# A change to a kernel

A Trainium2 kernel in Tile. Each change is traced through the code before it is run; then its result is given, and at the end why.

## The inputs

From the reference program:

~~~python
kernel_name = 'mk_flamingo_gated_d4_seqx_r8_5b54b5'
~~~

The reference program's inputs, by name, type and shape:

~~~text
x: float32 [32, 128, 128]
ctx_2048: float32 [32, 128, 256]
itok_Bx1_68_817: int32 [32, 1]
mask_BxS2_ik0: int32 [32, 128]
mask_BxS2_if0: int32 [32, 128]
g_xattn: float32 [4]
g_ffn: float32 [4]
L0_xattn_b: float32 [128]
L0_ffn_w1_w: float32 [512, 128]
L0_ffn_w1_s: float32 [512]
L0_ffn_w2_w: float32 [512, 128]
L0_ffn_w2_s: float32 [512]
L0_ffn_h1_w: float32 [512, 512]
L0_ffn_h1_s: float32 [512]
L0_ffn_h2_w: float32 [512, 512]
L0_ffn_h2_s: float32 [512]
L0_ffn_w3_w: float32 [128, 512]
L0_ffn_w3_s: float32 [128]
L1_xattn_w_qkv: float32 [384, 128]
L1_xattn_w_proj: float32 [128, 128]
L1_xattn_b_proj: float32 [128]
L1_ffn_g1: float32 [128]
L1_ffn_g2: float32 [128]
L1_ffn_w_down: float32 [128, 64]
L1_ffn_wq: float32 [64, 64]
L1_ffn_wk: float32 [64, 64]
L1_ffn_wv: float32 [64, 64]
L1_ffn_w_up: float32 [64, 128]
L1_ffn_router_w: float32 [128, 8]
L1_ffn_w1: float32 [8, 128, 256]
L1_ffn_w2: float32 [8, 256, 128]
L1_ffn_w3: float32 [8, 128, 256]
L2_xattn_b: float32 [1]
L2_ffn_gamma: float32 [128]
L2_ffn_beta: float32 [128]
L2_ffn_Wg: float32 [8, 128]
L2_ffn_bg: float32 [8]
L2_ffn_W1: float32 [8, 512, 128]
L2_ffn_b1: float32 [8, 512]
L2_ffn_W2: float32 [8, 128, 512]
L2_ffn_b2: float32 [8, 128]
L3_xattn_W_in: float32 [128, 128]
L3_xattn_b_in: float32 [128]
L3_xattn_g_res: float32 [128]
L3_xattn_g_init: float32 [256]
L3_ffn_w_gate: float32 [512, 128]
L3_ffn_w_up: float32 [512, 128]
L3_ffn_w_down: float32 [128, 512]
~~~

## The kernel

This version passes the check below. Parts that the changes do not touch are left out, as marked.

~~~python
import math
from contextlib import ExitStack
from itertools import chain
import ml_dtypes
import numpy as np
import concourse.bass as bass
import concourse.tile as tile
from concourse import mybir
from concourse._compat import with_exitstack
F32 = mybir.dt.float32
F32R = mybir.dt.float32r
BF = mybir.dt.bfloat16
I32 = mybir.dt.int32
AF = mybir.ActivationFunctionType
ALU = mybir.AluOpType
AX = mybir.AxisListType
PSUM = bass.MemoryType.PSUM
# ... lines 18 to 25 stand in the diff
        self.at, self.n = {}, 0
        for name, w in widths.items():
            self.at[name] = (self.n, w)
            self.n += w
    def __call__(self, t, name, parts=slice(None)):
        a, w = self.at[name]
# ... lines 32 to 50 stand in the diff
    ctx: ExitStack,
    tc: tile.TileContext,
    x: bass.AP,
    ctx_kT: bass.AP,
    ctx_all: bass.AP,
    seq_len: bass.AP,
    mask: bass.AP,
    patch_lens: bass.AP,
    cst_d: bass.AP,
    cbf_d: bass.AP,
    col_d: bass.AP,
# ... lines 62 to 72 stand in the diff
    B = x.shape[0]
    NG = B // NB
    cp = ctx.enter_context(tc.tile_pool(name="const", bufs=1))
    row = cp.tile([P, ROW.n], F32, name="row")
    nc.sync.dma_start(out=row, in_=row_d.partition_broadcast(P))
    seq_i = cp.tile([P, B], I32, name="seq_i")
    nc.sync.dma_start(out=seq_i, in_=seq_len.partition_broadcast(P))
    cst = cp.tile([P, CST.n], F32, name="cst")
    nc.sync.dma_start(out=cst, in_=cst_d)
    col = cp.tile([P, COL.n], F32, name="col")
    nc.sync.dma_start(out=col, in_=col_d)
    cbf = cp.tile([P, CBF.n], BF, name="cbf")
    nc.sync.dma_start(out=cbf, in_=cbf_d)
    dram = ctx.enter_context(tc.tile_pool(name="stacks", bufs=1, space=DRAM))
    xs = []
# ... lines 88 to 92 left out
    def load_weights(stack, cols, src, names, label):
        wp = stack.enter_context(tc.tile_pool(name=label, bufs=1))
        t = wp.tile([P, cols.n], F32, name=label)
        for name in names:
            nc.sync.dma_start(out=cols(t, name), in_=cols(src, name))
        return t
# ... lines 99 to 106 left out
    ident = CST(cst, "ident")
    ones = CST(cst, "ones")
    ident_b = CBF(cbf, "ident")
    ones_b = CBF(cbf, "ones")
    iota_p = CST(cst, "iota_p")
# ... lines 112 to 114 left out
    gates = cp.tile([P, 8], F32, name="gates")
# ... lines 116 to 126 left out
    def split3(hi, mid, lo, src, scratch):
        nc.vector.tensor_copy(hi, src)
        nc.vector.tensor_tensor(scratch, src, hi, ALU.subtract)
        nc.vector.tensor_copy(mid, scratch)
        nc.vector.tensor_tensor(lo, scratch, mid, ALU.subtract)
    bias_rows = {}
    with tc.tile_pool(name="prep", bufs=1) as pp, tc.tile_pool(name="prep_ps", bufs=2, space=PSUM) as ppp:
        for name, bias in (("bias0", bias0), ("bias2", bias2)):
            parts = pp.tile([P, 3, B], BF, tag=f"parts_{name}", name=f"parts_{name}")
            rest = pp.tile([P, B], F32, tag="rest", name=f"rest_{name}")
            split3(parts[:, 0], parts[:, 1], parts[:, 2], bias, rest)
            tp = ppp.tile([3 * B, P], BF, tag="tp", name=f"tp_{name}")
# ... lines 139 to 144 left out
    def rpow(pool, ss, n, eps=EPS):
# ... lines 146 to 149 left out
    def bc(a, n=D):
        return a[:, :, None].to_broadcast([a.shape[0], a.shape[1], n])
# ... lines 152 to 157 left out
    def layernorm(pool, a, tag="y", bufs=None, halves=False):
        s = pool.tile([P, NB], F32, tag="st", name="s")
        nc.vector.tensor_reduce(s, a, AX.X, ALU.add)
        nc.vector.tensor_scalar(s, s, -1.0 / D, None, ALU.mult)
        xc = pool.tile([P, NB, D], F32, tag="scr", name="xc")
        nc.vector.tensor_tensor(xc, a, bc(s), ALU.add)
        r = rms_scale(pool, xc)
        y = pool.tile([P, NB, D], F32, tag=tag, name="y", bufs=bufs)
        if halves:
            for e in range(2):
                nc.vector.tensor_tensor(
                    y[:, :, 64 * e : 64 * (e + 1)].rearrange("p b (h d) -> p b h d", d=8),
                    xc.rearrange("p b (h e d) -> p e b h d", e=2, d=8)[:, e],
                    r[:, :, None, None].to_broadcast([P, NB, 8, 8]), ALU.mult,
                )
        else:
            nc.vector.tensor_tensor(y, xc, bc(r), ALU.mult)
        return y
    def transposed(psum, a, n=D, bufs=None):
        tp = psum.tile([P, NB, P], F32, tag="tp", name="tp", bufs=bufs)
        for b in range(NB):
            nc.tensor.transpose(tp[:n, b, :], a[:, b, :], ident)
        return tp[:n]
    def flat(a):
        return a.rearrange("p b s -> p (b s)")
    def add_gated(xg, i, res):
        nc.vector.scalar_tensor_tensor(flat(xg), flat(res), gates[:, i : i + 1], flat(xg), ALU.mult, ALU.add)
# ... lines 185 to 194 left out
        rest = pool.tile([P, NB * P], F32, tag="rest", name="rest", bufs=1)[:n]
# ... lines 196 to 216 left out
        def __init__(self, pool, psum, avs, H, d, n_keys, bias=None):
            self.pool, self.psum, self.avs, self.bias = pool, psum, avs, bias
            self.H, self.halves = H, max(1, d // 8)
            self.d = d // self.halves
            self.blocks = 4 * self.halves
            self.slots, self.ahead = {}, {}
            for n in ["q"] + [f"k{i}" for i in range(n_keys)]:
                tiles = []
                for i in range(self.N):
                    t = pool.tile([P, self.blocks, NB, P], BF, name=f"stack_{n}{i}", bufs=1)
                    eng = nc.vector if i % 2 == 0 else nc.gpsimd
                    rows = t.rearrange("p m b k -> p (m b k)")
                    eng.memset(rows, 0.0)
                    if n == "q" and bias:
                        eng.memset(rows[64:96], 1.0)
                    if n != "q":
                        eng.memset(rows[96:99], 1.0)
                    tiles.append(t)
                self.slots[n] = [0, tiles]
# ... lines 236 to 266 left out
        def __init__(self):
            self.todo, self.last, self.afters, self.place = [], None, [], [[], []]
        def run(self, parts, before, after):
            for weights, products in parts:
                self.todo.append([weights, products, None])
                self.turn(self.AHEAD)
                next(before, None)
            self.todo[-1][2] = after
            for _ in before:
                pass
# ... lines 277 to 306 left out
    def attention(r, g, q, keys, values, o, following=None, causal=False):
        pool, psum = r.pool, r.psum
# ... lines 309 to 311 left out
        loaded = r.ahead
# ... lines 313 to 326 left out
        def unit(u):
            state = {}
            def maxima(bp):
# ... lines 330 to 359 left out
                if bp == 1:
# ... lines 361 to 363 left out
                    rest = pool.tile([P, 16], F32, tag="mrest", name="mrest")
                    split3(negp[:, 0], negp[:, 1], negp[:, 2], whole, rest)
                    to_place.append(lambda: placed(negp, dq))
            def placed(negp, dq):
                tp = psum.tile([48, P], BF, tag="tp", name="tpn")
                nc.tensor.transpose(tp, negp.rearrange("p c x -> p (c x)"), ident_b)
                rows = pool.tile([48, P], BF, tag="mrows", name="mrows")
                nc.vector.tensor_copy(rows, tp)
                first = 4 * (r.halves - 1)
# ... lines 373 to 375 left out
            def weights(bp):
# ... lines 377 to 391 left out
            def products(bp):
# ... lines 393 to 405 left out
                nc.scalar.copy(flat(ot), av)
                to_finish.append(lambda: normalized(ot))
            def normalized(ot):
                tp = psum.tile([P, NB, 4, 32], F32, tag="tp", name="tpo")
                for b in range(NB):
                    nc.tensor.transpose(tp[:, b].rearrange("p s r -> p (s r)"), ot[:, b, :], ident)
                rd = pool.tile([P, NB, 4], F32, tag="rd", name="rd")
                nc.vector.reciprocal(rd, tp[:, :, :, dv])
                nc.vector.tensor_tensor(
                    o[:, :, 4 * u * dv : 4 * (u + 1) * dv].rearrange("p b (h d) -> p b h d", h=4),
                    tp[:, :, :, 0:dv], rd[:, :, :, None].to_broadcast([P, NB, 4, dv]), ALU.mult,
                )
            return maxima, weights, products
        for u in range(n_units):
            maxima, weights, products = unit(u)
# ... lines 421 to 494 stand in the diff
        pipe = Pipe()
        for g in range(NG):
            pipe.run(attend(g), before(g + 1) if g + 1 < NG else iter(()), lambda g=g: after(g))
        pipe.drain()
    def following(at, g, keys):
        return (lambda: (at[g + 1][0], keys(g + 1))) if g + 1 < NG else None
    def attention_pools(stack, name):
        pool = stack.enter_context(tc.tile_pool(name=name, bufs=2))
        stack.enter_context(nc.allow_low_precision(reason="exact parts"))
        psum = stack.enter_context(tc.tile_pool(name=f"{name}_ps", bufs=2, space=PSUM))
        avs = []
        for i in range(2):
            av = psum.tile([P, 512], F32, name=f"av{i}", bufs=1)
            nc.vector.memset(av, 0.0)
            avs.append(av)
# ... lines 510 to 512 left out
        psum = stack.enter_context(tc.tile_pool(name=f"{name}_ps", bufs=2, space=PSUM))
# ... lines 514 to 521 left out
    with ExitStack() as stack:
        pool, psum, avs = attention_pools(stack, "a0")
        stacks = Stacks(pool, psum, avs, 16, 8, 1, "bias0")
        at0 = {}
        def before(g):
# ... lines 527 to 529 left out
            yield
            q = parts_of(pool, flat(transposed(psum, y)), 16, f"q0_{g}", True, 8 ** -0.5)
            k = parts_of(pool, kT, 16, f"k0_{g}", False)
            ctx_keys.append(k)
# ... lines 534 to 537 left out
            q, k, va, o = at0[g]
            return attention(stacks, g, q, [k], [va], o, following(at0, g, lambda n: [at0[n][1]]))
        def after(g):
            add_gated(xs[g], 0, at0.pop(g)[-1])
            yield
# ... lines 543 to 548 stand in the diff
        def first(g):
            y = layernorm(pool, xs[g])
            xT = pool.tile([P, NB * P], F32, tag="xT", name="xT")
            nc.vector.tensor_copy(xT, flat(transposed(psum, y)))
            return xT
        after = first(0)
        for g in range(NG):
            xT = after
            after = first(g + 1) if g + 1 < NG else None
            h = pool.tile([P, 4, 512], F32, tag="h", name="h", bufs=4)
            for f in range(4):
                fs = slice(f * P, (f + 1) * P)
                p1 = psum.tile([P, 512], F32, tag="h", name="p1", bufs=4)
                nc.tensor.matmul(p1, lhsT=W0(w0, "w1")[:, fs], rhs=xT, start=True, stop=True)
                p2 = psum.tile([P, 512], F32, tag="h", name="p2", bufs=4)
                nc.tensor.matmul(p2, lhsT=W0(w0, "w2")[:, fs], rhs=xT, start=True, stop=True)
                sil = pool.tile([P, 512], F32, tag="sil", name="sil")
# ... lines 566 to 569 left out
            for wt, sc in ((h1, "h1s"), (h2, "h2s")):
                hn = pool.tile([P, 4, 512], F32, tag="h", name="hn", bufs=4)
                for f in range(4):
                    ph = psum.tile([P, 512], F32, tag="h", name="ph", bufs=4)
                    for c in range(4):
                        nc.tensor.matmul(
                            ph, lhsT=wt[:, c, f * P : (f + 1) * P], rhs=h[:, c, :], start=c == 0, stop=c == 3
# ... lines 577 to 586 left out
    with ExitStack() as stack:
        pool, psum, avs = attention_pools(stack, "a1")
# ... lines 589 to 591 left out
        def before(g):
            y = layernorm(pool, xs[g], bufs=1)
            yield
            xT = pool.tile([P, NB, P], F32, tag="xT", name="xT", bufs=1)
            nc.scalar.copy(xT, transposed(psum, y))
            yield
            pq = psum.tile([P, NB, P], F32, tag="tp", name="pq")
            nc.tensor.matmul(flat(pq), lhsT=qkv[:, 0:128], rhs=flat(xT), start=True, stop=True)
            q = parts_of(pool, flat(pq), 16, f"q1_{g}", True, 8 ** -0.5)
            pk = psum.tile([P, NB, P], F32, tag="tp", name="pk")
# ... lines 602 to 604 left out
            pv = psum.tile([P, NB, D], F32, tag="tp", name="pv")
# ... lines 606 to 614 left out
        def after(g):
            o = at1.pop(g)[-1]
            oT = pool.tile([P, NB, P], F32, tag="oT", name="oT", bufs=1)
            nc.scalar.copy(oT, transposed(psum, o))
            yield
            po = psum.tile([P, NB, D], F32, tag="tp", name="po")
            for b in range(NB):
                nc.tensor.matmul(po[:, b, :], lhsT=oT[:, b, :], rhs=WA(wa, "proj"), start=True, stop=False)
                nc.tensor.matmul(
                    po[:, b, :], lhsT=ones_row, rhs=ROW(row, "b_proj", slice(0, 1)), start=False, stop=True
                )
# ... lines 626 to 635 stand in the diff
            at1f = {}
            def before(g):
                y = layernorm(pool, xs[g], bufs=3)
                yield
                h = pool.tile([P, NB, D], F32, tag="scr", name="h")
                nc.vector.tensor_tensor(h, y, bc(rms_scale(pool, y)), ALU.mult)
                yield
                hT = pool.tile([P, NB, P], F32, tag="scr", name="hT")
                nc.scalar.mul(hT, transposed(psum, h), COL(col, "g1"))
                pc = psum.tile([P, NB, P], F32, tag="tp", name="pc")
                nc.tensor.matmul(flat(pc)[0:64], lhsT=WA(wa, "down"), rhs=flat(hT), start=True, stop=True)
                cT = pool.tile([64, NB, P], F32, tag="cT", name="cT", bufs=1)
                nc.scalar.copy(cT, pc[0:64])
                yield
# ... lines 650 to 653 left out
                        pr = psum.tile([P, NB, P], F32, tag="tp", name="pr")[0:64]
# ... lines 655 to 666 left out
                pv = psum.tile([P, NB, P], F32, tag="tp", name="pv")
# ... lines 668 to 674 left out
            def attend(g):
                q, k, va, o, _ = at1f[g]
                return attention(stacks, g, q, [k], [va], o, following(at1f, g, lambda n: [at1f[n][1]]), causal=True)
            def after(g):
                _, _, _, o, y = at1f.pop(g)
                oT = pool.tile([64, NB, P], F32, tag="oT", name="oT", bufs=1)
                nc.scalar.copy(oT, transposed(psum, o, 64))
                po = psum.tile([P, NB, D], F32, tag="tp", name="po")
                for b in range(NB):
                    nc.tensor.matmul(
                        po[:, b, :], lhsT=oT[:, b, :], rhs=WA(wa, "up", slice(0, 64)), start=True, stop=True
                    )
                x1 = pool.tile([P, NB, D], F32, tag="x1", name="x1", bufs=1)
# ... lines 688 to 739 stand in the diff
                va = augmented(pool, values_of(pool, g), 8, 16, "va", nc.gpsimd.tensor_copy)
                o = pool.tile([P, NB, D], F32, tag="o", name="o", bufs=3)
                at2[g] = q, va, o
            def attend(g):
                q, va, o = at2[g]
                return attention(stacks, g, q, [ctx_keys[g]], [va], o, following(at2, g, lambda n: [ctx_keys[n]]))
            def after(g):
# ... lines 747 to 755 stand in the diff
                pl = psum.tile([P, NB, 8], F32, tag="tp", name="pl")
                for b in range(NB):
                    nc.tensor.matmul(pl[:, b, :], lhsT=fT[:, b, :], rhs=wg, start=True, stop=False)
# ... lines 759 to 801 stand in the diff
        psum = stack.enter_context(tc.tile_pool(name="x3_ps", bufs=2, space=PSUM))
        lens = pool.tile([P, B], F32, tag="lens", name="lens", bufs=1)
        nc.vector.tensor_copy(lens, lens_i)
        pe = psum.tile([P, B], F32, tag="cnt", name="pe", bufs=1)
        nc.tensor.matmul(pe, lhsT=CST(cst, "tri"), rhs=lens, start=True, stop=True)
        ends = pool.tile([P, B], F32, tag="ends", name="ends", bufs=1)
        nc.vector.tensor_scalar(ends, pe, -1.0, None, ALU.add)
        wrap = pool.tile([P, B], F32, tag="wrap", name="wrap", bufs=1)
        nc.vector.tensor_scalar(wrap, ends, 0.0, float(P), ALU.is_lt, ALU.mult)
        nc.vector.tensor_tensor(ends, ends, wrap, ALU.add)
        cnt = psum.tile([P, B], F32, tag="cnt", name="cnt", bufs=1)
        for g in range(NG):
            hot = pool.tile([P, NB, P], BF, tag="hot", name="hot")
            nc.vector.tensor_tensor(
                hot,
                CST(cst, "iota_s")[:, None, :].to_broadcast([P, NB, P]),
                bc(ends[:, g * NB : (g + 1) * NB], P),
                ALU.is_equal,
            )
            for b in range(NB):
                at = g * NB + b
# ... lines 823 to 830 stand in the diff
            nc.gpsimd.tensor_tensor(sq[:, :, 0, :], ck, ck, ALU.mult)
            v = values_of(pool, g)
            nc.gpsimd.tensor_tensor(sq[:, :, 1, :], v, v, ALU.mult)
            ss = pool.tile([P, NB], F32, tag="st", name="ss2")
            nc.vector.tensor_reduce(ss, sq, AX.XY, ALU.add)
            r = rpow(pool, ss, 2 * D)
            u = pool.tile([P, NB, D], F32, tag="u", name="u")
            nc.vector.tensor_tensor(u, ck, bc(r), ALU.mult)
            nc.gpsimd.tensor_tensor(
                u, u, ROW(row, "g_init")[:, None, :].to_broadcast([P, NB, D]), ALU.mult
            )
            pd = psum.tile([P, NB, D], F32, tag="a", name="pd")
            nc.tensor.matmul(flat(pd), lhsT=CST(cst, "decay"), rhs=flat(u), start=True, stop=True)
            dep = pool.tile([P, NB, D], F32, tag="dep", name="dep")
            nc.scalar.copy(dep, pd)
            pg = psum.tile([P, NB, P], F32, tag="a", name="pg")
            for b in range(NB):
                at = g * NB + b
                nc.tensor.matmul(
                    pg[:, b, :], lhsT=bound[:, at : at + 1].to_broadcast([P, P]), rhs=CBF(cbf, "tri"),
                    start=True, stop=True,
                )
# ... lines 853 to 858 stand in the diff
            hT = pool.tile([P, NB, P], F32, tag="hT", name="hT")
            nc.scalar.mul(hT, transposed(psum, h), COL(col, "g_res"))
            po = psum.tile([P, NB, D], F32, tag="y", name="po")
            for b in range(NB):
                nc.tensor.matmul(po[:, b, :], lhsT=hT[:, b, :], rhs=W3(w3, "w_in"), start=True, stop=False)
                nc.tensor.matmul(po[:, b, :], lhsT=pick[:, b, :], rhs=dep[:, b, :], start=False, stop=False)
                nc.tensor.matmul(
                    po[:, b, :], lhsT=ones_row, rhs=ROW(row, "b_in", slice(0, 1)), start=False, stop=True
                )
            add_gated(xs[g], 3, po)
    with ExitStack() as stack:
        stack.enter_context(nc.allow_low_precision(reason="small integers, exact in bfloat16"))
        pool, psum = mlp_pools(stack, "f3")
        names = ("gate", "up", "down")
# ... lines 873 to 907 left out
        def first(g):
            y = layernorm(pool, xs[g])
            q, inv = quantized(y, D, "x")
            tp = psum.tile([P, NB, P], BF, tag="tp", name="tpq")
            for b in range(NB):
                nc.tensor.transpose(tp[:, b, :], q[:, b, :], ident_b)
            qT = pool.tile([P, NB, P], BF, tag="qT", name="qT")
            nc.scalar.copy(qT, tp)
            fg = pool.tile([P, 2, NB], F32, tag="fg", name="fg")
            for i in range(2):
                nc.vector.tensor_scalar(fg[:, i, :], inv, winv[:, i : i + 1], None, ALU.mult)
            h = pool.tile([P, NB, 512], F32, tag="h", name="h")
            for b in range(NB):
                pg = psum.tile([P, 512], F32, tag="h", name="pg", bufs=4)
                nc.tensor.matmul(pg, lhsT=qT[:, b, :], rhs=wq["gate"], start=True, stop=True)
                pu = psum.tile([P, 512], F32, tag="h", name="pu", bufs=4)
                nc.tensor.matmul(pu, lhsT=qT[:, b, :], rhs=wq["up"], start=True, stop=True)
                sil = pool.tile([P, 512], F32, tag="sil", name="sil")
                nc.scalar.activation(sil, pg, AF.Silu, scale=fg[:, 0, b : b + 1])
                nc.vector.scalar_tensor_tensor(
                    h[:, b, :], pu, fg[:, 1, b : b + 1], sil, ALU.mult, ALU.mult
                )
            return h
        h = first(0)
        for g in range(NG):
            after = first(g + 1) if g + 1 < NG else None
# ... lines 934 to 936 left out
            for b in range(NB):
                tp = psum.tile([P, 4, P], BF, tag="tp", name="tph")
# ... lines 939 to 952 left out
def _constants():
    bf = ml_dtypes.bfloat16
    p = np.arange(P)
    r = p % 32
    tri = (p[:, None] <= p[None, :]).astype(np.float32)
    inv_freq = (1.0 / np.float32(10000.0) ** (np.arange(0, 4, 2, dtype=np.float32) / np.float32(4))).astype(np.float32)
    ang = p[None, :].astype(np.float32) * inv_freq[(p % 4) // 2][:, None]
    cos = np.cos(ang.astype(np.float64))
    sin = np.sin(ang.astype(np.float64)) * np.where(p % 2 == 0, -1.0, 1.0)[:, None]
    dt = -math.log(-math.expm1(-0.001))
    lag = p[None, :] - p[:, None]
    decay = np.where(lag >= 0, np.exp(-dt * np.maximum(lag, 0)), 0.0) * math.exp(-0.001)
    def same(a, n):
        return (a[:, None] == np.arange(n)[None, :]).astype(np.float32)
# ... lines 967 to 978 stand in the diff
    return cst, cbf
def _layout(i):
    f = np.float32
    def by_chunk(a):
        return a.reshape(-1, P, a.shape[1]).transpose(1, 0, 2).reshape(P, -1)
    def column(v):
        return v.reshape(-1, P).T
    def rows(a):
        return np.concatenate([a, np.zeros((P - a.shape[0], a.shape[1]), f)]) if a.shape[0] < P else a
    def swapped(w):
# ... lines 989 to 997 stand in the diff
    ])
    cst, cbf = _constants()
    ctx = i["ctx_2048"]
    return dict(
# ... lines 1002 to 1004 left out
        seq_len=i["itok_Bx1_68_817"].reshape(-1),
        mask=i["mask_BxS2_ik0"].T,
        patch_lens=i["mask_BxS2_if0"].T,
        cst=cst,
        cbf=cbf,
        col=pack(
            COL, s1=column(i["L0_ffn_w1_s"]), s2=column(i["L0_ffn_w2_s"]), h1s=column(i["L0_ffn_h1_s"]),
# ... lines 1012 to 1018 stand in the diff
            W0, w1=i["L0_ffn_w1_w"].T, w2=i["L0_ffn_w2_w"].T, h1=by_chunk(i["L0_ffn_h1_w"].T),
            h2=by_chunk(i["L0_ffn_h2_w"].T), w3=by_chunk(i["L0_ffn_w3_w"].T),
        ),
        wa=pack(
            WA, qkv=i["L1_xattn_w_qkv"].T, proj=i["L1_xattn_w_proj"].T, down=i["L1_ffn_w_down"],
# ... lines 1024 to 1043 stand in the diff
    from concourse.bass_utils import run_bass_kernel_spmd as _run
    nc = _bacc.Bacc("TRN2", target_bir_lowering=False, num_devices=1)
    arrays, args = {}, []
    for name, a in _layout({k: np.asarray(v) for k, v in inputs.items()}).items():
        a = np.ascontiguousarray(a)
        arrays[f"in_{name}_dram"] = a
        args.append(nc.dram_tensor(f"in_{name}_dram", a.shape, mybir.dt.from_np(a.dtype), kind="ExternalInput").ap())
    args.append(nc.dram_tensor("out_0_dram", inputs["x"].shape, F32, kind="ExternalOutput").ap())
# ... lines 1052 to 1055 left out
~~~

## The check

Each version is built for the chip and then run in the instruction-level simulator with its race detector on. The run must end, and the outputs must be finite and agree with the reference within bounds. A version can fail by a data race, a semaphore race, a deadlock, NaN or inf, wrong values, a read of memory that it has not written, or a refusal by the build. The simulator fills memory that was never written with NaN and refuses most reads of bytes that still belong to an earlier tile. Tile gives a tile its slot at its first write; tiles of one tag take their slots in the order in which the code first writes them, while other ready work may be reordered; a deadlock over slots is found when the kernel is built.

## Change 1, to the kernel above

~~~diff
--- before.py
+++ after.py
@@ -18,8 +18,13 @@
 DRAM = bass.MemoryType.DRAM
 P = 128
 NB = 4
+E = 8
+SLOTS = 512
+CAP = 4096
 D = 128
 EPS = 1e-5
+MORE = (2 * CAP - E) // SLOTS
+BLOCKS = E * CAP // SLOTS + MORE + 1
 MAGIC = 12582912.0
 class _Cols:
     def __init__(self, **widths):
@@ -32,19 +37,17 @@
         return t[parts, a : a + w]
 CST = _Cols(
     ident=128, cosq=128, sinq=128, cosk=128, sink=128, iota_s=128, decay=128, tri=128, ones=128,
-    iota_p=1, rev=8,
+    iota_p=1, rev=8, room=8,
 )
-CBF = _Cols(ident=128, ones=128, pick=32, causal=128, tri=128)
+CBF = _Cols(ident=128, ones=128, causal=128, tri=128)
 COL = _Cols(
-    s1=4, s2=4, h1s=4, h2s=4, w3s=1, g1=1, g2=1, gamma=1, beta=1, g_res=1, b=1, b1=32,
+    s1=4, s2=4, h1s=4, h2s=4, w3s=1, g1=1, g2=1, gamma=1, beta=1, g_res=1, b=1,
 )
 ROW = _Cols(g_init=128, b_proj=128, b_in=128, bg=8, gates=8, b=1)
 W0 = _Cols(w1=512, w2=512, h1=2048, h2=2048, w3=512)
-W1 = _Cols(
-    w1=2048, w3=2048, w2=2048,
-)
 WA = _Cols(qkv=384, proj=128, down=64, q=64, qs=64, k=64, ks=64, v=64, up=128, router=8)
-W2 = _Cols(w1=4096, w2=4096)
+E1 = _Cols(w1=256, w3=256, w2=256)
+E2 = _Cols(w1=512, w2=512, b1=4, b2=1)
 W3 = _Cols(w_in=128, gate=512, up=512, down=512)
 @with_exitstack
 def tile_flamingo_gated(
@@ -62,11 +65,10 @@
     row_d: bass.AP,
     w0_d: bass.AP,
     wa_d: bass.AP,
-    w1_d: bass.AP,
-    w2_d: bass.AP,
+    e1_d: bass.AP,
+    e2_d: bass.AP,
     w3_d: bass.AP,
     wg_d: bass.AP,
-    b2_d: bass.AP,
     out: bass.AP,
 ):
     nc = tc.nc
@@ -421,74 +423,177 @@
             for bp in range(2):
                 maxima(bp)
                 yield (lambda f=weights, bp=bp: f(bp)), (lambda f=products, bp=bp: f(bp))
-    def top2_gates(pool, logits, gate, eps):
-        def t(tag):
-            return pool.tile([P, NB, 8], F32, tag=tag, name=tag)
-        def s(tag):
-            return pool.tile([P, NB], F32, tag=tag, name=tag)
-        tt = nc.vector.tensor_tensor
-        nm, p, z = s("t_nm"), t("t_p"), s("t_z")
-        nc.vector.tensor_reduce(nm, logits, AX.X, ALU.max, negate=True)
-        tt(p, logits, bc(nm, 8), ALU.add)
-        nc.scalar.activation(p, p, AF.Exp)
-        nc.vector.tensor_reduce(z, p, AX.X, ALU.add)
-        nc.vector.reciprocal(z, z)
-        tt(p, p, bc(z, 8), ALU.mult)
-        rev = CST(cst, "rev")[:, None, :].to_broadcast([P, NB, 8])
-        sels, tops, left = [], [], p
-        for i in range(2):
-            m, sel, r = s(f"t_m{i}"), t(f"t_s{i}"), s("t_r")
-            nc.vector.tensor_reduce(m, left, AX.X, ALU.max)
-            tt(sel, left, bc(m, 8), ALU.is_equal)
-            tt(sel, sel, rev, ALU.mult)
-            nc.vector.tensor_reduce(r, sel, AX.X, ALU.max)
-            tt(sel, sel, bc(r, 8), ALU.is_equal)
-            if i == 0:
-                left = t("t_l")
-                nc.vector.scalar_tensor_tensor(flat(left), flat(sel), -4.0, flat(p), ALU.mult, ALU.add)
-            sels.append(sel)
-            tops.append(m)
-        den = s("t_d")
-        tt(den, tops[0], tops[1], ALU.add)
-        if eps:
-            nc.vector.tensor_scalar(den, den, eps, None, ALU.add)
-        nc.vector.reciprocal(den, den)
-        tt(sels[0], sels[0], sels[1], ALU.add)
-        tt(p, p, sels[0], ALU.mult)
-        tt(gate, p, bc(den, 8), ALU.mult)
-    def gate_rows(pool, psum, keep, gate, name):
-        parts = pool.tile([P, 3, NB * 8], BF, tag="gparts", name="gparts")
-        rest = pool.tile([P, NB * 8], F32, tag="grest", name="grest")
-        split3(parts[:, 0], parts[:, 1], parts[:, 2], flat(gate), rest)
-        tp = psum.tile([96, P], BF, tag="tp", name="tpg")
-        nc.tensor.transpose(tp, parts.rearrange("p a b -> p (a b)"), ident_b)
-        rows = keep.tile([96, P], BF, name=name)
-        nc.vector.tensor_copy(rows, tp)
-        return rows
-    def experts(pool, psum, xT, hidden, w2, n_f, rows):
-        y = psum.tile([P, NB * P], F32, tag="y", name="ye")
-        def first(e):
-            hid = hidden(e, xT)
-            pg = psum.tile([P, NB, P], F32, tag="gate", name="pg", bufs=1)
+    class Routes:
+        def __init__(self, keep, name):
+            self.name = name
+            self.slot = keep.tile([P, NG, 2, NB], I32, name=f"slot_{name}")
+            self.weight = keep.tile([P, NG, 2, NB], F32, name=f"weight_{name}")
+            self.total = keep.tile([P, E], BF, name=f"total_{name}")
+            nc.vector.memset(self.total, 0.0)
+            self.room = by_expert.pop()
+        def rows(self):
+            return self.room.rearrange("n p (c d) -> (n p c) d", d=D)
+        def apart(self, ins, what, reason):
+            key = f"{what}_{self.name}"
+            tc.declare_no_dep(ins.ins, group=key, reason=reason)
+            tc.add_to_no_dep_group(key, ins.ins)
+        def take(self, pool, psum, g, logits, rows, gate, eps):
+            def t(tag):
+                return pool.tile([P, NB, E], F32, tag=tag, name=tag)
+            def s(tag):
+                return pool.tile([P, NB], F32, tag=tag, name=tag)
+            tt = nc.vector.tensor_tensor
+            nm, p, z = s("t_nm"), t("t_p"), s("t_z")
+            nc.vector.tensor_reduce(nm, logits, AX.X, ALU.max, negate=True)
+            tt(p, logits, bc(nm, E), ALU.add)
+            nc.scalar.activation(p, p, AF.Exp)
+            nc.vector.tensor_reduce(z, p, AX.X, ALU.add)
+            nc.vector.reciprocal(z, z)
+            tt(p, p, bc(z, E), ALU.mult)
+            rev = CST(cst, "rev")[:, None, :].to_broadcast([P, NB, E])
+            sels = pool.tile([P, 2, NB, E], F32, tag="t_s", name="t_s")
+            tops = pool.tile([P, 2, NB], F32, tag="t_m", name="t_m")
+            left = p
+            for i in range(2):
+                sel, r = sels[:, i], s("t_r")
+                nc.vector.tensor_reduce(tops[:, i], left, AX.X, ALU.max)
+                tt(sel, left, bc(tops[:, i], E), ALU.is_equal)
+                tt(sel, sel, rev, ALU.mult)
+                nc.vector.tensor_reduce(r, sel, AX.X, ALU.max)
+                tt(sel, sel, bc(r, E), ALU.is_equal)
+                if i == 0:
+                    left = t("t_l")
+                    nc.vector.scalar_tensor_tensor(flat(left), flat(sel), -4.0, flat(p), ALU.mult, ALU.add)
+            mine = pool.tile([P, NB, E], BF, tag="t_mine", name="t_mine")
+            tt(mine, sels[:, 0], sels[:, 1], ALU.add)
+            before = pool.tile([P, NB, E], BF, tag="t_bef", name="t_bef")
+            nc.vector.tensor_copy(before[:, 0], self.total)
+            for b in range(1, NB):
+                tt(before[:, b], before[:, b - 1], mine[:, b - 1], ALU.add)
+            tt(self.total, before[:, NB - 1], mine[:, NB - 1], ALU.add)
+            pos = psum.tile([P, NB, E], F32, tag="tp", name="pos")
+            nc.tensor.matmul(flat(pos), lhsT=CBF(cbf, "tri"), rhs=flat(mine), start=True, stop=False)
+            nc.tensor.matmul(flat(pos), lhsT=ones_b, rhs=flat(before), start=False, stop=True)
+            at = t("t_at")
+            tt(at, pos, CST(cst, "room")[:, None, :].to_broadcast([P, NB, E]), ALU.add)
+            tt(sels, sels, at[:, None].to_broadcast([P, 2, NB, E]), ALU.mult)
+            slot = pool.tile([P, 2, NB], F32, tag="t_slot", name="t_slot")
+            nc.vector.tensor_reduce(slot, sels, AX.X, ALU.add)
+            nc.vector.tensor_copy(self.slot[:, g], slot)
             for b in range(NB):
-                at = 8 * b + e
-                nc.tensor.matmul(
-                    pg[:, b, :], lhsT=CBF(cbf, "pick", slice(0, 96))[:, at : at + 1].to_broadcast([96, P]), rhs=rows,
-                    start=True, stop=True,
+                for k in range(2):
+                    ins = nc.gpsimd.indirect_dma_start(
+                        out=self.rows(), out_offset=bass.IndirectOffsetOnAxis(ap=self.slot[:, g, k, b : b + 1], axis=0),
+                        in_=rows[:, b, :], in_offset=None,
+                    )
+                    self.apart(ins, "rows", "no two tokens share a slot")
+            den = s("t_d")
+            tt(den, tops[:, 0], tops[:, 1], ALU.add)
+            if eps:
+                nc.vector.tensor_scalar(den, den, eps, None, ALU.add)
+            nc.vector.reciprocal(den, den)
+            nc.vector.scalar_tensor_tensor(
+                self.weight[:, g], tops, gates[:, gate : gate + 1], den[:, None, :].to_broadcast([P, 2, NB]),
+                ALU.mult, ALU.mult,
+            )
+        def tables(self, pool, psum):
+            n = MORE
+            cnt = psum.tile([E, 1], F32, tag="tp", name="cnt")
+            nc.tensor.matmul(cnt, lhsT=self.total, rhs=ones_b[:, 0:1], start=True, stop=True)
+            nx = pool.tile([E, 1], F32, tag="nx", name="nx", bufs=1)
+            nc.vector.tensor_scalar(nx, cnt, 1.0 / SLOTS, 0.5 - 0.5 / SLOTS, ALU.mult, ALU.add)
+            nc.vector.tensor_scalar(nx, nx, MAGIC, -MAGIC, ALU.add, ALU.add)
+            nb = pool.tile([E, 1], BF, tag="nb", name="nb", bufs=1)
+            nc.vector.tensor_scalar(nb, nx, -1.0, 0.0, ALU.add, ALU.max)
+            pe = psum.tile([1, 2, E], F32, tag="tp", name="pe")
+            nc.tensor.matmul(pe[:, 0], lhsT=nb, rhs=CBF(cbf, "tri", slice(0, E))[:, 0:E], start=True, stop=True)
+            nc.tensor.matmul(pe[:, 1], lhsT=nb, rhs=ident_b[0:E, 0:E], start=True, stop=True)
+            ends = pool.tile([1, 2, E], F32, tag="ends", name="ends", bufs=1)
+            nc.vector.tensor_copy(ends, pe)
+            ge = pool.tile([1, n, E], F32, tag="ge", name="ge", bufs=1)
+            iota = CST(cst, "iota_s", slice(0, 1))[:, 0:n]
+            tt = nc.vector.tensor_tensor
+            tt(ge, bc(iota, E), ends[:, 0][:, None, :].to_broadcast([1, n, E]), ALU.is_ge)
+            row = pool.tile([1, 3, n], F32, tag="row", name="row", bufs=1)
+            nc.vector.tensor_reduce(row[:, 0], ge, AX.X, ALU.add)
+            tt(ge, ge, ends[:, 1][:, None, :].to_broadcast([1, n, E]), ALU.mult)
+            nc.vector.tensor_reduce(row[:, 1], ge, AX.X, ALU.add)
+            tt(row[:, 1], iota, row[:, 1], ALU.subtract)
+            nc.vector.tensor_scalar(row[:, 2], row[:, 0], float(CAP // SLOTS), 1.0, ALU.mult, ALU.add)
+            tt(row[:, 1], row[:, 1], row[:, 2], ALU.add)
+            nc.vector.tensor_scalar(row[:, 0], row[:, 0], float(E - 1), None, ALU.min)
+            table = pool.tile([1, 2, n], I32, tag="table", name="table", bufs=1)
+            nc.vector.tensor_copy(table, row[:, 0:2])
+            return table
+        def run(self, pool, psum, weights, cols, turned, hidden, n_f, finish):
+            def static(i):
+                return slice(i * (CAP // SLOTS), i * (CAP // SLOTS) + 1), slice(i, i + 1)
+            def dynamic(i):
+                vals = [
+                    nc.values_load(
+                        table[0:1, k, i : i + 1], engines=[mybir.EngineType.SP], min_val=0, max_val=top,
+                        skip_runtime_bounds_check_because="bounded where the table is made",
+                    )
+                    for k, top in ((1, BLOCKS - 1), (0, E - 1))
+                ]
+                return bass.ds(vals[0], 1), bass.ds(vals[1], 1)
+            def load(i):
+                block, e = static(i) if i < E else dynamic(i - E)
+                w = pool.tile([P, cols.n], F32, tag="w", name="w", bufs=3)
+                nc.sync.dma_start(out=w, in_=weights[e].rearrange("o p n -> (o p) n"))
+                xt = pool.tile([P, SLOTS // P, D], F32, tag="xt", name="xt", bufs=3)
+                ins = nc.sync.dma_start(
+                    out=xt.rearrange("p c d -> p (c d)"), in_=self.room[block].rearrange("o p n -> (o p) n")
                 )
-            nc.vector.tensor_tensor(hid, hid, flat(pg)[:, None, :].to_broadcast([P, n_f, NB * P]), ALU.mult)
-            return hid
-        hid = first(0)
-        for e in range(8):
-            after = first(e + 1) if e < 7 else None
-            for f in range(n_f):
-                nc.tensor.matmul(
-                    y, lhsT=w2(e, f), rhs=hid[:, f, :], start=e == f == 0, stop=e == 7 and f == n_f - 1
-                )
-            hid = after
-        yT = pool.tile([P, NB, P], F32, tag="yT", name="yT")
-        nc.scalar.copy(flat(yT), y)
-        return transposed(psum, yT, bufs=1)
+                self.apart(ins, "tiles", "no two tiles share a block")
+                return block, w, xt
+            def first(i):
+                block, w, xt = loaded.pop(i)
+                xT = pool.tile([P, SLOTS], F32, tag="xT", name="xT")
+                turned(xT, flat(transposed(psum, xt)))
+                return block, w, hidden(w, xT)
+            def second(block, w, hid):
+                y = psum.tile([P, SLOTS], F32, tag="y", name="ye", bufs=1)
+                w2 = cols(w, "w2").rearrange("p (f d) -> p f d", d=D)
+                for f in range(n_f):
+                    nc.tensor.matmul(y, lhsT=w2[:, f, :], rhs=hid[:, f, :], start=f == 0, stop=f == n_f - 1)
+                yT = pool.tile([P, NB, P], F32, tag="yT", name="yT")
+                finish(flat(yT), w, y)
+                return block, yT
+            def third(block, yT):
+                yt = pool.tile([P, NB, D], F32, tag="yt", name="yt")
+                nc.vector.tensor_copy(yt, transposed(psum, yT))
+                ins = nc.sync.dma_start(out=self.room[block].rearrange("o p n -> (o p) n"), in_=flat(yt))
+                self.apart(ins, "tiles", "no two tiles share a block")
+            n = E + MORE
+            loaded = {0: load(0), 1: load(1)}
+            table = self.tables(pool, psum)
+            hid, done = first(0), None
+            for i in range(n):
+                if i + 2 < n:
+                    loaded[i + 2] = load(i + 2)
+                after = first(i + 1) if i + 1 < n else None
+                if done:
+                    third(*done)
+                done = second(*hid)
+                hid = after
+            third(*done)
+        def fetch(self, pool, g):
+            got = pool.tile([P, 2, NB, D], F32, tag="got", name="got")
+            for b in range(NB):
+                for k in range(2):
+                    nc.gpsimd.indirect_dma_start(
+                        out=got[:, k, b, :], out_offset=None, in_=self.rows(),
+                        in_offset=bass.IndirectOffsetOnAxis(ap=self.slot[:, g, k, b : b + 1], axis=0),
+                    )
+            return got
+        def add(self, g, got):
+            for b in range(NB):
+                for k in range(2):
+                    nc.vector.scalar_tensor_tensor(
+                        xs[g][:, b, :], got[:, k, b, :], self.weight[:, g, k, b : b + 1], xs[g][:, b, :],
+                        ALU.mult, ALU.add,
+                    )
     def attention_layer(before, attend, after):
         for _ in before(0):
             pass
@@ -543,6 +648,17 @@
         attention_layer(before, attend, after)
     with ExitStack() as stack:
         pool, psum = mlp_pools(stack, "f0")
+        zeros = pool.tile([P, SLOTS // P * D], F32, name="zeros", bufs=1)
+        nc.gpsimd.memset(zeros, 0.0)
+        by_expert = []
+        for i in range(2):
+            t = dram.tile([BLOCKS, P, SLOTS // P * D], F32, name=f"by_expert{i}")
+            for n in range(0, BLOCKS, 16):
+                nc.sync.dma_start(
+                    out=t[n : n + 16].rearrange("n p m -> p n m"),
+                    in_=zeros[:, None, :].to_broadcast([P, 16, SLOTS // P * D]),
+                )
+            by_expert.append(t)
         h1 = W0(w0, "h1").rearrange("p (c o) -> p c o", c=4)
         h2 = W0(w0, "h2").rearrange("p (c o) -> p c o", c=4)
         w3 = W0(w0, "w3").rearrange("p (c o) -> p c o", c=4)
@@ -626,10 +742,8 @@
             add_gated(xs[g], 1, po)
             yield
         attention_layer(before, attend, after)
+    routes1 = Routes(cp, "r1")
     with ExitStack() as outer:
-        keep = outer.enter_context(tc.tile_pool(name="keep1", bufs=1))
-        w1 = load_weights(outer, W1, w1_d, W1.at, "w1")
-        tTs, gts = [], []
         with ExitStack() as stack:
             pool, psum, avs = attention_pools(stack, "a1f")
             stacks = Stacks(pool, psum, avs, 16, 4, 1)
@@ -688,52 +802,48 @@
                 nc.vector.tensor_tensor(x1, po, y, ALU.add)
                 add_gated(xs[g], 5, x1)
                 yield
-                t = pool.tile([P, NB, D], F32, tag="ta", bufs=1, name="t")
+                t = pool.tile([P, NB, D], F32, tag="ta", name="t")
                 nc.vector.tensor_tensor(t, x1, bc(rms_scale(pool, x1)), ALU.mult)
                 yield
-                tT = keep.tile([P, NB, P], F32, name=f"tT_{g}")
+                tT = pool.tile([P, NB, P], F32, tag="tT", name="tT", bufs=1)
                 nc.scalar.mul(tT, transposed(psum, t), COL(col, "g2"))
                 pl = psum.tile([P, NB, 8], F32, tag="tp", name="pl")
                 for b in range(NB):
                     nc.tensor.matmul(pl[:, b, :], lhsT=tT[:, b, :], rhs=WA(wa, "router"), start=True, stop=True)
-                gt = pool.tile([P, NB, 8], F32, tag="gt", name="gt")
-                top2_gates(pool, pl, gt, 0.0)
-                yield
-                tTs.append(tT)
-                gts.append(gate_rows(pool, psum, keep, gt, f"gates_{g}"))
+                routes1.take(pool, psum, g, pl, t, 5, 0.0)
                 yield
             attention_layer(before, attend, after)
         with ExitStack() as stack:
             pool, psum = mlp_pools(stack, "f1")
-            ew1 = W1(w1, "w1").rearrange("p (e f) -> p e f", e=8)
-            ew3 = W1(w1, "w3").rearrange("p (e f) -> p e f", e=8)
-            ew2 = W1(w1, "w2").rearrange("p (e f d) -> p e f d", e=8, f=2)
-            def swiglu(e, xT):
-                hid = pool.tile([P, 2, 512], F32, tag="hid", name="hid", bufs=3)
+            def turned(xT, tp):
+                nc.scalar.mul(xT, tp, COL(col, "g2"))
+            def swiglu(w, xT):
+                hid = pool.tile([P, 2, SLOTS], F32, tag="hid", name="hid", bufs=3)
                 for f in range(2):
                     fs = slice(f * P, (f + 1) * P)
-                    p1 = psum.tile([P, 512], F32, tag="h", name="p1", bufs=4)
-                    nc.tensor.matmul(p1, lhsT=ew1[:, e, fs], rhs=flat(xT), start=True, stop=True)
-                    p3 = psum.tile([P, 512], F32, tag="h", name="p3", bufs=4)
-                    nc.tensor.matmul(p3, lhsT=ew3[:, e, fs], rhs=flat(xT), start=True, stop=True)
-                    sil = pool.tile([P, 512], F32, tag="sil", name="sil", bufs=3)
+                    p1 = psum.tile([P, SLOTS], F32, tag="h", name="p1", bufs=4)
+                    nc.tensor.matmul(p1, lhsT=E1(w, "w1")[:, fs], rhs=xT, start=True, stop=True)
+                    p3 = psum.tile([P, SLOTS], F32, tag="h", name="p3", bufs=4)
+                    nc.tensor.matmul(p3, lhsT=E1(w, "w3")[:, fs], rhs=xT, start=True, stop=True)
+                    sil = pool.tile([P, SLOTS], F32, tag="sil", name="sil", bufs=3)
                     nc.scalar.activation(sil, p1, AF.Silu)
                     nc.vector.tensor_tensor(hid[:, f, :], p3, sil, ALU.mult)
                 return hid
-            for g in range(NG):
-                add_gated(xs[g], 5, experts(pool, psum, tTs[g], swiglu, lambda e, f: ew2[:, e, f, :], 2, gts[g]))
+            def finish(yT, w, y):
+                nc.scalar.copy(yT, y)
+            routes1.run(pool, psum, e1_d, E1, turned, swiglu, 2, finish)
+    routes2 = Routes(cp, "r2")
     with ExitStack() as outer:
-        keep = outer.enter_context(tc.tile_pool(name="keep2", bufs=1))
-        w2 = keep.tile([P, 4096], F32, name="w2")
-        nc.sync.dma_start(out=w2, in_=W2(w2_d, "w1"))
-        b2 = keep.tile([NB * 8, NB * D], F32, name="b2")
-        nc.sync.dma_start(out=b2, in_=b2_d)
-        fTs, gts = [], []
         with ExitStack() as stack:
             pool, psum, avs = attention_pools(stack, "a2")
             stacks = Stacks(pool, psum, avs, 8, 16, 1, "bias2")
-            at2 = {}
+            at2, gots = {}, {}
             def before(g):
+                if g == 0:
+                    gots[0] = routes1.fetch(pool, 0)
+                if g + 1 < NG:
+                    gots[g + 1] = routes1.fetch(pool, g + 1)
+                routes1.add(g, gots.pop(g))
                 y = layernorm(pool, xs[g], halves=True)
                 yield
                 q = parts_of(pool, flat(transposed(psum, y)), 16, f"q2_{g}", True, 0.25)
@@ -747,9 +857,10 @@
                 add_gated(xs[g], 2, at2.pop(g)[-1])
                 y = layernorm(pool, xs[g], tag="y2", bufs=1)
                 yield
-                yn = layernorm(pool, y, tag="yn", bufs=1)
+                yn = layernorm(pool, y, tag="yn", bufs=2)
+                add_gated(xs[g], 6, y)
                 yield
-                fT = keep.tile([P, NB, P], F32, name=f"fT_{g}")
+                fT = pool.tile([P, NB, P], F32, tag="fT", name="fT", bufs=1)
                 nc.vector.tensor_scalar(
                     flat(fT), flat(transposed(psum, yn)), COL(col, "gamma"), COL(col, "beta"), ALU.mult, ALU.add
                 )
@@ -759,43 +870,25 @@
                     nc.tensor.matmul(
                         pl[:, b, :], lhsT=ones_row, rhs=ROW(row, "bg", slice(0, 1)), start=False, stop=True
                     )
-                gt = pool.tile([P, NB, 8], F32, tag="gt", name="gt")
-                top2_gates(pool, pl, gt, 1e-8)
-                yield
-                pgt = psum.tile([P, P], F32, tag="tp", name="pgt")
-                nc.tensor.transpose(pgt[: NB * 8], gt.rearrange("p b e -> p (b e)"), ident)
-                gT = pool.tile([NB * 8, P], F32, tag="gT", name="gT", bufs=1)
-                nc.scalar.copy(gT, pgt[: NB * 8])
-                fTs.append(fT)
-                gts.append(gate_rows(pool, psum, keep, gt, f"gates2_{g}"))
-                yield
-                pb2 = psum.tile([P, NB, D], F32, tag="tp", name="pb2")
-                nc.tensor.matmul(flat(pb2), lhsT=gT, rhs=b2, start=True, stop=True)
-                res = pool.tile([P, NB, D], F32, tag="res", name="res", bufs=1)
-                nc.vector.tensor_tensor(res, pb2, y, ALU.add)
-                add_gated(xs[g], 6, res)
+                routes2.take(pool, psum, g, pl, yn, 6, 1e-8)
                 yield
             attention_layer(before, attend, after)
         with ExitStack() as stack:
             pool, psum = mlp_pools(stack, "f2")
-            gw1 = w2.rearrange("p (e f) -> p e f", e=8)
-            down = pool.tile([P, 4096], F32, name="down", bufs=1)
-            for e in range(8):
-                at = slice(512 * e, 512 * (e + 1))
-                nc.sync.dma_start(out=down[:, at], in_=W2(w2_d, "w2")[:, at])
-            gw2 = down.rearrange("p (e f d) -> p e f d", e=8, f=4)
-            def gelu(e, xT):
-                hid = pool.tile([P, 4, 512], F32, tag="hid", name="hid", bufs=3)
+            def turned(xT, tp):
+                nc.vector.tensor_scalar(xT, tp, COL(col, "gamma"), COL(col, "beta"), ALU.mult, ALU.add)
+            def gelu(w, xT):
+                hid = pool.tile([P, 4, SLOTS], F32, tag="hid", name="hid", bufs=3)
                 for f in range(4):
-                    ph = psum.tile([P, 512], F32, tag="h", name="ph", bufs=4)
+                    ph = psum.tile([P, SLOTS], F32, tag="h", name="ph", bufs=4)
                     nc.tensor.matmul(
-                        ph, lhsT=gw1[:, e, f * P : (f + 1) * P], rhs=flat(xT), start=True, stop=True
+                        ph, lhsT=E2(w, "w1")[:, f * P : (f + 1) * P], rhs=xT, start=True, stop=True
                     )
-                    at = 4 * e + f
-                    nc.scalar.activation(hid[:, f, :], ph, AF.Gelu, bias=COL(col, "b1")[:, at : at + 1])
+                    nc.scalar.activation(hid[:, f, :], ph, AF.Gelu, bias=E2(w, "b1")[:, f : f + 1])
                 return hid
-            for g in range(NG):
-                add_gated(xs[g], 6, experts(pool, psum, fTs[g], gelu, lambda e, f: gw2[:, e, f, :], 4, gts[g]))
+            def finish(yT, w, y):
+                nc.scalar.activation(yT, y, AF.Identity, bias=E2(w, "b2"))
+            routes2.run(pool, psum, e2_d, E2, turned, gelu, 4, finish)
     w3 = load_weights(ctx, W3, w3_d, W3.at, "w3")
     with ExitStack() as stack:
         pool = stack.enter_context(tc.tile_pool(name="x3", bufs=2))
@@ -823,8 +916,11 @@
                 nc.tensor.matmul(cnt[:, at : at + 1], lhsT=hot[:, b, :], rhs=ones_b[:, 0:1], start=True, stop=True)
         bound = pool.tile([P, B], BF, tag="bound", name="bound", bufs=1)
         nc.vector.tensor_scalar(bound, cnt, 1.0, None, ALU.min)
+        after = routes2.fetch(pool, 0)
         for g in range(NG):
             bs = slice(g * NB, (g + 1) * NB)
+            got = after
+            after = routes2.fetch(pool, g + 1) if g + 1 < NG else None
             ck = pool.tile([P, NB, D], F32, tag="ck", name="ck", bufs=3)
             nc.sync.dma_start(out=ck, in_=ctx_all[bs, :, 0:D].rearrange("b s d -> s b d"))
             sq = pool.tile([P, NB, 2, D], F32, tag="sq2", name="sq2")
@@ -853,6 +949,7 @@
             pick = pool.tile([P, NB, P], F32, tag="pick", name="pick")
             nc.vector.tensor_scalar(flat(pick), flat(pg), -1.0, 0.0, ALU.add, ALU.max)
             nc.vector.tensor_scalar(flat(pick), flat(pick), float(P - 1), iota_p, ALU.min, ALU.is_equal)
+            routes2.add(g, got)
             y = layernorm(pool, xs[g])
             h = pool.tile([P, NB, D], F32, tag="h", name="h")
             nc.vector.tensor_tensor(h, y, bc(rms_scale(pool, y)), ALU.mult)
@@ -967,12 +1064,12 @@
     parts = dict(
         ident=np.eye(P), cosq=0.5 * cos, sinq=0.5 * sin, cosk=cos, sink=sin,
         iota_s=np.tile(p, (P, 1)), decay=decay, tri=tri, ones=np.ones((P, P)), iota_p=p[:, None],
-        rev=np.tile(8 - np.arange(8), (P, 1)),
+        rev=np.tile(8 - np.arange(8), (P, 1)), room=np.tile(CAP * np.arange(E) - 1, (P, 1)),
     )
     cst = np.concatenate([np.asarray(parts[n], np.float32) for n in CST.at], axis=1)
     later = np.where(p[None, :] > p[:, None], -1e30, 0.0)
     parts = dict(
-        ident=np.eye(P), ones=np.ones((P, P)), pick=same(np.where(p < 96, r, -1), 32),
+        ident=np.eye(P), ones=np.ones((P, P)),
         causal=later, tri=tri,
     )
     cbf = np.concatenate([np.asarray(parts[n], np.float32).astype(bf) for n in CBF.at], axis=1)
@@ -989,9 +1086,6 @@
         return w.reshape(64, 16, 4)[:, :, [1, 0, 3, 2]].reshape(64, 64)
     def pack(cols, **parts):
         return np.ascontiguousarray(np.concatenate([rows(parts[n]) for n in cols.at], axis=1))
-    b2 = np.zeros((NB, 8, NB, D), f)
-    for b in range(NB):
-        b2[b, :, b, :] = i["L2_ffn_b2"]
     row = np.concatenate([
         i["L3_xattn_g_init"][:D], i["L1_xattn_b_proj"], i["L3_xattn_b_in"], i["L2_ffn_bg"],
         i["g_xattn"], i["g_ffn"], i["L2_xattn_b"],
@@ -1012,7 +1106,7 @@
             h2s=column(i["L0_ffn_h2_s"]), w3s=column(i["L0_ffn_w3_s"]),
              g1=column(i["L1_ffn_g1"]), g2=column(i["L1_ffn_g2"]),
             gamma=column(i["L2_ffn_gamma"]), beta=column(i["L2_ffn_beta"]), g_res=column(i["L3_xattn_g_res"]),
-            b=column(i["L0_xattn_b"]), b1=column(i["L2_ffn_b1"].reshape(-1)),
+            b=column(i["L0_xattn_b"]),
         ),
         row=row,
         w0=pack(
@@ -1024,20 +1118,23 @@
             q=i["L1_ffn_wq"], qs=swapped(i["L1_ffn_wq"]), k=i["L1_ffn_wk"],
             ks=swapped(i["L1_ffn_wk"]), v=i["L1_ffn_wv"], up=i["L1_ffn_w_up"], router=i["L1_ffn_router_w"],
         ),
-        w1=pack(
-            W1, w1=i["L1_ffn_w1"].transpose(1, 0, 2).reshape(P, -1), w3=i["L1_ffn_w3"].transpose(1, 0, 2).reshape(P, -1),
-            w2=by_chunk(i["L1_ffn_w2"].reshape(-1, D)),
+        e1=np.concatenate(
+            [i["L1_ffn_w1"], i["L1_ffn_w3"], i["L1_ffn_w2"].reshape(E, 2, P, D).transpose(0, 2, 1, 3).reshape(E, P, -1)],
+            axis=2,
         ),
-        w2=pack(
-            W2, w1=i["L2_ffn_W1"].transpose(2, 0, 1).reshape(P, -1),
-            w2=by_chunk(i["L2_ffn_W2"].transpose(0, 2, 1).reshape(-1, D)),
+        e2=np.concatenate(
+            [
+                i["L2_ffn_W1"].transpose(0, 2, 1),
+                i["L2_ffn_W2"].transpose(0, 2, 1).reshape(E, 4, P, D).transpose(0, 2, 1, 3).reshape(E, P, -1),
+                i["L2_ffn_b1"].reshape(E, 4, P).transpose(0, 2, 1), i["L2_ffn_b2"][:, :, None],
+            ],
+            axis=2,
         ),
         w3=pack(
             W3, w_in=i["L3_xattn_W_in"].T, gate=i["L3_ffn_w_gate"].T, up=i["L3_ffn_w_up"].T,
             down=by_chunk(i["L3_ffn_w_down"].T),
         ),
         wg=i["L2_ffn_Wg"].T,
-        b2=b2.reshape(NB * 8, NB * D),
     )
 def kernel(**inputs):
     import concourse.bacc as _bacc
~~~

### Trace

**Step 1. The hunks, in order.**
- Constants: E=8, SLOTS=512, CAP=4096, MORE=(8192-8)//512=15, BLOCKS=64+15+1=80.
- Column tables: CST gains `room`. CBF loses `pick` and COL loses `b1`. E1 (768 columns) and E2 (1029 columns) replace W1 and W2.
- Signature: `e1_d`, `e2_d` replace `w1_d`, `w2_d`; `b2_d` goes.
- `Routes` replaces `top2_gates`, `gate_rows` and `experts`. It adds const tiles slot, weight and total, and a DRAM room. `take` scatters, `tables` and `run` process blocks, `fetch` and `add` gather back.
- f0 zeroes two DRAM tiles.
- a1f: `t` takes default bufs, `tT` is pooled, `take` is called. f1 becomes `routes1.run`.
- a2: fetch and add in `before`, `yn` bufs=2, early gated add of `y`, `take`. f2 becomes `routes2.run`.
- x3: fetch one group ahead, add before the layernorm.
- Host: `room`, e1, e2.

**Step 2. Host layout against the arguments.** The printed dict order is `w0, wa, e1, e2, w3, wg`, then out, as in the signature. e1 is 256+256+256=768 wide, and the w2 part goes [E,2,P,D] to [E,P,2,D], so `cols(w, "w2")` viewed as (f d) gives rows f*128+p. e2 is 512+512+4+1=1029. `b1` [E,4,P] to [E,P,4] matches the old column 4e+f. `weights[e]` is [1,P,n] and folds to [P,n]. Shapes close. Whether an omitted line still names `pick` cannot be seen.

**Step 3. Slot arithmetic.** `tri[p,q]` is 1 for p<=q, so `tri.T @ mine` is an inclusive prefix over partitions. `ones_b` times `before` adds every earlier chunk and group. Do BF counts stay exact? `total` is per partition, at most B=32 (CAP/128), exact in bf16; sums up to 4096 form in fp32 PSUM. `at` adds 4096e-1, so expert 0's first token gets slot 0 and a full expert 7 ends at 32767. `left` subtracts 4 at the first choice, so the two choices differ. Slots are unique, which answers the skill page on DMA ("DMA: Bandwidth & Descriptors"), where a repeated scatter index keeps only one writer.

**Step 4. Accumulation of `pos`.** The first matmul has start=True over all 32 columns and the second start=False over the same 32: one group. In `pe`, two start=True matmuls share a bank on disjoint columns. By the PSUM page the second clears bits, not data, and nothing accumulates afterwards. Both results survive.

**Step 5. Block table.** nx = round((cnt-0.5)/512+0.5). cnt=512 gives 1.499 to 1; 513 gives 1.501 to 2; 1024 gives 2.499 to 2; 1025 gives 2.501 to 3; 0 gives 0.499 to 0. No tie occurs. nb=max(nx-1,0). Is 15 enough? The sum of nb is at most (8192-8)/512=15.98, so 15. For i, `row[0]` counts ends<=i, `row[1]` becomes i-start, then adds 8e+1. With nb=(2,0,1,...): i=0 gives expert 0 block 1; i=1 block 2; i=2 has ends 2,2 passed, so expert 2, start 2, block 17; i=3 passes all, e=8, block 0+65. With all nb zero, i=14 gives 14+65=79, the last block; the expert is clamped to 7 after row 2 is taken. Static blocks are 8e. All blocks are distinct and within bounds.

**Step 6. Table order.** `table` holds (expert, block). `dynamic` reads k=1 with top 79 first as block, then k=0 with top 7. The matching return order closes it. `table` is a closure name first needed at load(8), in trip i=6, after it is assigned.

**Step 7. DRAM bytes.** Zeroing covers range(0,80,16), five chunks of 16, so every block is written. `rows()` maps a slot to (n p c); the load gives partition p, chunk c; `transposed` goes chunk by chunk, and `third` transposes back into yt[p,c,d] and writes flat. Row order is preserved. Padding rows are zero at input and finite through SiLU, Gelu and affine; their outputs are not gathered.

**Step 8. Suppressed dependencies.** Group `rows_*` holds only scatters; group `tiles_*` holds the loads and stores of `run`. Could a store pass its own block's load? `yt` comes from `yT`, `y`, `hid`, `xT`, `xt`, each a tracked SBUF or PSUM tile, so the store follows the landed load. Other pairs touch different blocks (Step 5). Scatter against zeroing, tile load against scatter, and gather against store cross groups or are outside them, so they keep their edges. The builder's handling of earlier members of a group cannot be read here; the printed declarations do not remove those edges.

**Step 9. Slots in `run`.** Trip i issues load(i+2): w_i, w_{i+1}, w_{i+2} are live, and w_{i-1} was last read in second(i-1) one trip before. bufs=3 suffices. First trip: loads 0 and 1, first(0), load 2, first(1), second(0). Middle trip i=7: load(9), first(8), third(6), second(7). Last trip i=22: no load, no first, third(21), second(22), then third(22). yT has two slots and one carried. `y` bufs=1: `finish` reads it at once. Known PSUM: h 4, tp 2, y 1, seven banks; `cnt` and `pe` use tag tp in sequence. No cycle.

**Step 10. Slots in `take`.** `pl` is read by the reduce and by `tt(p, ...)` before `pos` takes a tp slot. `t_r` is used twice, serially. `t` (bufs 2) and `yn` stay readable until their eight scatters end, through tracked reads. `slot[:, g]` is a distinct region per group.

**Step 11. Fetch and add.** Is `got` with two buffers short? before(0) writes got0 and got1, then adds 0. before(1) writes got2, into the slot freed by add(0). The last group fetches nothing. x3 has the same pattern. The gather needs every store of `run`, all issued earlier. No printed line between reads xs[g] in need of the missing part: a2 adds before its layernorm, and x3 adds before its own.

**Step 12. Mathematics.** The old code scaled `hid` by the gate before a linear w2; scaling after is equal. `weight` = top*gate/den, eps included for r2. b2 enters by `bias=E2(w, "b2")` and is then weighted as before; `y` is added with gate 6. Scattered rows are unscaled, and `turned` applies g2, or gamma and beta, exactly once.

**Step 13. Operands and space.** GpSimd touches only SBUF and DRAM; each Vector instruction has at most one PSUM tensor; bias operands are [P,1]. Writing BF `nb` outside a visible permission resembles `bound` in x3, also an elementwise write and not a reduction. Resident w1 (24 KiB), w2 and the kept transposes leave; `got` adds 8 KiB, f2's w about 12 KiB. Large net fall while attention runs. Registers: a block value lives about four trips, so roughly four block values on SP, plus the expert value of the load under way.

**Step 14. Weighing.** No fault follows from the printed lines. The riskiest access is the dynamic load and store of `self.room[block]` under `apart`; `tt(row[:, 1], row[:, 1], row[:, 2], ALU.add)`, with its bounds from Step 5, keeps blocks distinct, and the data chain orders each pair. Residual risk is a race from the dependency groups or a builder refusal over dynamic slices. The forecast is a pass.

Verdict before the run: it passes the check (chance of passing: 80 in 100).

### Result

The version passed the check. It also gave the right result on a Trainium2 chip.

## Why change 1 passed

A near version produced NaN or inf:

~~~text
NonfiniteError: xd_r1_9288 has 4864 nan elements, 7.421875%
~~~

From that version to this one (the hunks that bear on the fault; 5 others are left out):

~~~diff
--- before.py
+++ after.py
@@ -25,4 +25,5 @@
 EPS = 1e-5
 MORE = (2 * CAP - E) // SLOTS
+BLOCKS = E * CAP // SLOTS + MORE + 1
 MAGIC = 12582912.0
 class _Cols:
@@ -430,9 +431,11 @@
             self.total = keep.tile([P, E], BF, name=f"total_{name}")
             nc.vector.memset(self.total, 0.0)
-            blocks = E * CAP // SLOTS + 1
-            self.xd = dram.tile([blocks, P, SLOTS // P * D], F32, name=f"xd_{name}")
-            self.yd = dram.tile([blocks, P, SLOTS // P * D], F32, name=f"yd_{name}")
-        def rows(self, t):
-            return t.rearrange("n p (c d) -> (n p c) d", d=D)
+            self.room = by_expert.pop()
+        def rows(self):
+            return self.room.rearrange("n p (c d) -> (n p c) d", d=D)
+        def apart(self, ins, what, reason):
+            key = f"{what}_{self.name}"
+            tc.declare_no_dep(ins.ins, group=key, reason=reason)
+            tc.add_to_no_dep_group(key, ins.ins)
         def take(self, pool, psum, g, logits, rows, gate, eps):
             def t(tag):
@@ -542,7 +543,8 @@
                 nc.sync.dma_start(out=w, in_=weights[e].rearrange("o p n -> (o p) n"))
                 xt = pool.tile([P, SLOTS // P, D], F32, tag="xt", name="xt", bufs=3)
-                nc.sync.dma_start(
-                    out=xt.rearrange("p c d -> p (c d)"), in_=self.xd[block].rearrange("o p n -> (o p) n")
+                ins = nc.sync.dma_start(
+                    out=xt.rearrange("p c d -> p (c d)"), in_=self.room[block].rearrange("o p n -> (o p) n")
                 )
+                self.apart(ins, "tiles", "no two tiles share a block")
                 return block, w, xt
             def first(i):
@@ -646,4 +649,15 @@
     with ExitStack() as stack:
         pool, psum = mlp_pools(stack, "f0")
+        zeros = pool.tile([P, SLOTS // P * D], F32, name="zeros", bufs=1)
+        nc.gpsimd.memset(zeros, 0.0)
+        by_expert = []
+        for i in range(2):
+            t = dram.tile([BLOCKS, P, SLOTS // P * D], F32, name=f"by_expert{i}")
+            for n in range(0, BLOCKS, 16):
+                nc.sync.dma_start(
+                    out=t[n : n + 16].rearrange("n p m -> p n m"),
+                    in_=zeros[:, None, :].to_broadcast([P, 16, SLOTS // P * D]),
+                )
+            by_expert.append(t)
         h1 = W0(w0, "h1").rearrange("p (c o) -> p c o", c=4)
         h2 = W0(w0, "h2").rearrange("p (c o) -> p c o", c=4)
~~~

The place that could most easily have broken is the load of a partly filled block. Scatters write only rows that own a token, yet `in_=self.room[block]...` reads all 512 rows. What keeps it right is `nc.gpsimd.memset(zeros, 0.0)` and the loop `for n in range(0, BLOCKS, 16)`, which write all 80 blocks of both DRAM tiles before any scatter; `self.room = by_expert.pop()` hands one to each `Routes`.

The near version allocated `self.xd`, and no printed line of it zeroes that tile. Its message fits exactly: 4864 / 0.07421875 = 65536 = 128 x 512, one block, and 4864 / 128 = 38 rows of D without a token. Which block it was is not named.

The deciding rule is the check's own: memory never written is NaN. Padding rows stay in their own columns through the matmuls and are not gathered, so on a chip the old bytes, if finite, would probably not reach the output; not run.

Using one room for input and output is safe because block numbers are distinct, and each store's data descends from its own block's load through tracked tiles. Spare table entries reach at most block 14 + 65 = 79, inside `BLOCKS`.

The trace in hindsight. Step 7 decided it: "five chunks of 16, so every block is written", with padding rows zero; that is exactly what the near version lacked. Step 5 supports it with distinct blocks up to 79, and Step 8 orders load and store within a block. Step 2 left open whether an omitted line names `pick`; Step 8 left the builder's handling of groups open; Step 13 rested on a likeness to `bound` and a rough count of SP values. The build and the passing run settle these for this version. B=32 is inferred from CAP/128, and the seven banks of Step 9 count only printed tags, since part of `mlp_pools` is left out.

To carry over. When a change scatters rows into DRAM blocks and later loads whole blocks, count the rows no token fills and find the write that covers them, spare blocks included. If the same block is then overwritten under a declared no-dependency, check that block numbers are distinct and that the store's data comes from that block's load.
